# A change to a kernel

A Trainium2 kernel in Tile for eight cores. Each change is traced through the code before it is run; then its result is given, and at the end why.

## The reference

~~~python
import numpy as np
import jax
import jax.numpy as jnp
def _softmax(x, axis=-1):
    return jax.nn.softmax(x, axis=axis)
def _gelu(x):
    return jax.nn.gelu(x, approximate=True)
def _silu(x):
    return jax.nn.silu(x)
def _sigmoid(x):
    return jax.nn.sigmoid(x)
def _layernorm(x, axis=-1, eps=1e-05):
    m = jnp.mean(x, axis=axis, keepdims=True)
    v = jnp.var(x, axis=axis, keepdims=True)
    return (x - m) / jnp.sqrt(v + eps)
def _scatter_add(tgt, idx, src, axis=0):
    return tgt.at[idx].add(src)
def _segment_sum(src, seg, n):
    return jax.ops.segment_sum(src, seg, n)
kernel_name = 'mk_seq_preln_d1_jaxref_r4_f75eec'
def setup_float32(seed: int=0):
    np.random.seed(seed)
    _w = jnp.asarray
    def _L0_attn_setup():
        import jax, jax.numpy as jnp
        import numpy as np
        D_IN = 256
        D_OUT = 256
        key = jax.random.key(0)
        kx, kq, kk, kv = jax.random.split(key, 4)
        x = jax.random.normal(kx, (4, 512, D_IN), dtype=jnp.float32)
        s = 1.0 / np.sqrt(D_IN)
        Wq = jax.random.uniform(kq, (D_IN, D_OUT), jnp.float32, -s, s)
        Wk = jax.random.uniform(kk, (D_IN, D_OUT), jnp.float32, -s, s)
        Wv = jax.random.uniform(kv, (D_IN, D_OUT), jnp.float32, -s, s)
        return {'x': x, 'Wq': Wq, 'Wk': Wk, 'Wv': Wv}
    _L0_attn_in = _L0_attn_setup()
    def _L0_ffn_setup():
        import jax, jax.numpy as jnp
        import numpy as np
        B, S, H = (2, 512, 256)
        E_ROUTED = 8
        TOP_K = 2
        I = 512
        key = jax.random.key(0)
        ks = jax.random.split(key, 9)
        s = 0.02
        return {'x': jax.random.normal(ks[0], (B, S, H), dtype=jnp.float32), 'shared_gate': jax.random.normal(ks[1], (I, H), dtype=jnp.float32) * s, 'shared_up': jax.random.normal(ks[2], (I, H), dtype=jnp.float32) * s, 'shared_down': jax.random.normal(ks[3], (H, I), dtype=jnp.float32) * s, 'gate_w': jax.random.normal(ks[4], (E_ROUTED, H, I), dtype=jnp.float32) * s, 'up_w': jax.random.normal(ks[5], (E_ROUTED, H, I), dtype=jnp.float32) * s, 'down_w': jax.random.normal(ks[6], (E_ROUTED, I, H), dtype=jnp.float32) * s, 'router_w': jax.random.normal(ks[7], (E_ROUTED, H), dtype=jnp.float32) * s, 'routing_bias': jnp.zeros((E_ROUTED,), dtype=jnp.float32)}
    _L0_ffn_in = _L0_ffn_setup()
    _d = {'L0_attn_x': _L0_attn_in['x'], 'L0_attn_Wq': _L0_attn_in['Wq'], 'L0_attn_Wk': _L0_attn_in['Wk'], 'L0_attn_Wv': _L0_attn_in['Wv'], 'L0_ffn_shared_gate': _L0_ffn_in['shared_gate'], 'L0_ffn_shared_up': _L0_ffn_in['shared_up'], 'L0_ffn_shared_down': _L0_ffn_in['shared_down'], 'L0_ffn_gate_w': _L0_ffn_in['gate_w'], 'L0_ffn_up_w': _L0_ffn_in['up_w'], 'L0_ffn_down_w': _L0_ffn_in['down_w'], 'L0_ffn_router_w': _L0_ffn_in['router_w'], 'L0_ffn_routing_bias': _L0_ffn_in['routing_bias']}
    _x0 = _d['L0_attn_x']
    _d['L0_attn_x'] = jax.random.normal(jax.random.fold_in(jax.random.key(0), 1), (8, 512, 256), dtype=_x0.dtype)
    del _x0
    return _d
def reference_float32(L0_attn_x, L0_attn_Wq, L0_attn_Wk, L0_attn_Wv, L0_ffn_shared_gate, L0_ffn_shared_up, L0_ffn_shared_down, L0_ffn_gate_w, L0_ffn_up_w, L0_ffn_down_w, L0_ffn_router_w, L0_ffn_routing_bias):
    def _L0_attn_ref(x, Wq, Wk, Wv):
        import jax, jax.numpy as jnp
        import numpy as np
        D_IN = 256
        D_OUT = 256
        n = x.shape[1]
        q = jnp.einsum('bnd,de->bne', x, Wq)
        k = jnp.einsum('bnd,de->bne', x, Wk)
        v = jnp.einsum('bnd,de->bne', x, Wv)
        scores = jnp.einsum('bqe,bke->bqk', q, k)
        causal = jnp.tril(jnp.ones((n, n), dtype=bool))
        scores = jnp.where(causal, scores, -jnp.inf)
        attn = jax.nn.softmax(scores / jnp.sqrt(jnp.float32(k.shape[-1])), axis=-1)
        return jnp.einsum('bqk,bke->bqe', attn, v)
    def _L0_ffn_ref(x, shared_gate, shared_up, shared_down, gate_w, up_w, down_w, router_w, routing_bias):
        import jax, jax.numpy as jnp
        import numpy as np
        B, S, H = (2, 512, 256)
        E_ROUTED = 8
        TOP_K = 2
        I = 512
        b, s, h = x.shape
        shared = jnp.einsum('bsi,hi->bsh', jax.nn.silu(jnp.einsum('bsh,ih->bsi', x, shared_gate)) * jnp.einsum('bsh,ih->bsi', x, shared_up), shared_down)
        logits = jnp.einsum('bsh,eh->bse', x, router_w) + routing_bias
        probs = jax.nn.sigmoid(logits)
        scores, indices = jax.lax.top_k(probs, TOP_K)
        scores = scores / jnp.sum(scores, axis=-1, keepdims=True)
        t = b * s
        xf = x.reshape(t, h)
        idx = indices.reshape(t, TOP_K)
        sc = scores.reshape(t, TOP_K)
        w = jnp.zeros((t, E_ROUTED), dtype=x.dtype)
        w = w.at[jnp.arange(t)[:, None], idx].add(sc)
        g = jax.nn.silu(jnp.einsum('th,ehi->tei', xf, gate_w))
        u = jnp.einsum('th,ehi->tei', xf, up_w)
        combined = jnp.einsum('tei,eih,te->th', g * u, down_w, w)
        return shared + combined.reshape(b, s, h)
    x = L0_attn_x
    x = x + _L0_attn_ref(_layernorm(x, axis=-1), L0_attn_Wq, L0_attn_Wk, L0_attn_Wv)
    x = x + _L0_ffn_ref(_layernorm(x, axis=-1), L0_ffn_shared_gate, L0_ffn_shared_up, L0_ffn_shared_down, L0_ffn_gate_w, L0_ffn_up_w, L0_ffn_down_w, L0_ffn_router_w, L0_ffn_routing_bias)
    return x
_drawn_inputs = setup_float32
def setup_float32(seed=0):
    import zlib
    import numpy as np
    out = dict(_drawn_inputs(seed))
    spreads = {'L0_ffn_routing_bias': (0.0, 0.8)}
    factors = {'L0_ffn_gate_w': 3.398,
     'L0_ffn_up_w': 3.355,
     'L0_ffn_down_w': 3.355,
     'L0_ffn_router_w': 3.923,
     'L0_ffn_shared_gate': 2.858,
     'L0_ffn_shared_up': 2.692,
     'L0_ffn_shared_down': 2.703}
    for name, (base, spread) in spreads.items():
        noise = np.random.default_rng([zlib.crc32(name.encode()), seed]).standard_normal(out[name].shape)
        drawn = base * np.exp(spread * noise) if base else spread * noise
        out[name] = jnp.asarray(drawn.astype(out[name].dtype))
    for name, factor in factors.items():
        out[name] = (out[name] * factor).astype(out[name].dtype)
    return out
def setup_inputs():
    return {k: jnp.asarray(v).astype(jnp.bfloat16) for k, v in setup_float32(0).items()}
def reference(**inputs):
    out = reference_float32(**{k: v.astype(jnp.float32) for k, v in inputs.items()})
    return jax.tree.map(lambda v: v.astype(jnp.bfloat16), out)
~~~

## The kernel

This version passes the check below.

~~~python
import contextlib
from concourse import bass, dve_ops, mybir
from concourse.libnrt import (
    PhysicalAddress,
    get_dma_mask_from_physical,
    logical_to_physical_core_id,
)
from concourse.masks import make_identity
ALL = ("core_a", "core_b", "hbm")
BF = mybir.dt.bfloat16
F16 = mybir.dt.float16
F32 = mybir.dt.float32
I32 = mybir.dt.int32
U32 = mybir.dt.uint32
ALU = mybir.AluOpType
ACT = mybir.ActivationFunctionType
AX = mybir.AxisListType
ENG = mybir.EngineType
EPS = 1e-5
def input_shard_spec():
    return {"L0_attn_x": (ALL, None, None)}
def kernel(tc, ins, outs):
    nc = tc.nc
    out = outs[0]
    x_d = ins["L0_attn_x"][0].rearrange("(n p) d -> p n d", p=128)
    with contextlib.ExitStack() as es:
        cpool = es.enter_context(tc.sbuf_pool(name="consts", bufs=1))
        wpool = es.enter_context(tc.sbuf_pool(name="weights", bufs=1))
        apool = es.enter_context(tc.sbuf_pool(name="acts", bufs=1))
        tpool = es.enter_context(tc.sbuf_pool(name="tmp", bufs=3))
        psA = es.enter_context(tc.psum_pool(name="psA", bufs=7))
        psR = es.enter_context(tc.psum_pool(name="psR", bufs=1))
        def ps(shape, dt=F32):
            return psA.tile(shape, dt, name="psa", tag="psa")
        x = [apool.tile([128, 2, 256], BF, name=f"x{h}") for h in range(2)]
        nc.sync.dma_start(out=x[0][:], in_=x_d[:, 0:2, :])
        nc.scalar.dma_start(out=x[1][:], in_=x_d[:, 2:4, :])
        wqkv = []
        for i, k in enumerate(("Wq", "Wk", "Wv")):
            t = wpool.tile([128, 2, 256], BF, name=k)
            (nc.scalar if i == 0 else nc.sync).dma_start(out=t[:], in_=ins["L0_attn_" + k].rearrange("(c p) e -> p c e", p=128))
            wqkv.append(t)
        Wq, Wk, Wv = wqkv
        rw = wpool.tile([8, 256], BF, name="rw")
        nc.sync.dma_start(out=rw[:], in_=ins["L0_ffn_router_w"][:, :])
        rb = wpool.tile([1, 8], BF, name="rb")
        nc.sync.dma_start(out=rb[:], in_=ins["L0_ffn_routing_bias"].rearrange("(o e) -> o e", o=1))
        sraw = []
        for k in ("shared_gate", "shared_up"):
            t = wpool.tile([128, 4, 256], BF, name="raw_" + k)
            nc.sync.dma_start(out=t[:], in_=ins["L0_ffn_" + k].rearrange("(c p) h -> p c h", p=128))
            sraw.append(t)
        sdraw = wpool.tile([128, 2, 512], BF, name="raw_sd")
        nc.sync.dma_start(out=sdraw[:], in_=ins["L0_ffn_shared_down"].rearrange("(c p) i -> p c i", p=128))
        gW, uW, dW = [], [], []
        for e in range(8):
            g = wpool.tile([128, 2, 512], BF, name=f"gw{e}")
            u = wpool.tile([128, 2, 512], BF, name=f"uw{e}")
            d = wpool.tile([128, 4, 256], BF, name=f"dw{e}")
            nc.sync.dma_start(out=g[:], in_=ins["L0_ffn_gate_w"][e].rearrange("(c p) i -> p c i", p=128))
            nc.sync.dma_start(out=u[:], in_=ins["L0_ffn_up_w"][e].rearrange("(c p) i -> p c i", p=128))
            nc.sync.dma_start(out=d[:], in_=ins["L0_ffn_down_w"][e].rearrange("(c p) h -> p c h", p=128))
            gW.append(g)
            uW.append(u)
            dW.append(d)
        epsc = cpool.tile([128, 1], F32, name="epsc")
        nc.vector.memset(epsc[:], EPS)
        scr = cpool.tile([128, 1], F32, name="scr")
        warm = cpool.tile([128, 512], BF, name="warm")
        nc.vector.memset(warm[:], 0.0)
        ident = cpool.tile([128, 128], BF, name="ident")
        make_identity(nc, ident[:])
        identh = cpool.tile([128, 128], F16, name="identh")
        nc.gpsimd.tensor_copy(identh[:], ident[:])
        cmask = cpool.tile([128, 128], BF, name="cmask")
        nc.gpsimd.memset(cmask[:], 0.0)
        nc.gpsimd.affine_select(
            out=cmask[:], in_=cmask[:], compare_op=ALU.is_ge, fill=1e30,
            base=0, pattern=[[-1, 128]], channel_multiplier=1,
        )
        mhalf = cpool.tile([128, 2], F32, name="mhalf")
        nc.gpsimd.memset(mhalf[:], -0.5)
        ones = cpool.tile([128, 128], BF, name="ones")
        nc.gpsimd.memset(ones[:], 1.0)
        tri = cpool.tile([128, 128], BF, name="tri")
        nc.gpsimd.affine_select(
            out=tri[:], in_=ones[:], compare_op=ALU.is_gt, fill=0.0,
            base=0, pattern=[[1, 128]], channel_multiplier=-1,
        )
        def iota(name, shape, pattern, dt, base=0, mult=0):
            t = cpool.tile(shape, dt, name=name)
            nc.gpsimd.iota(t[:], pattern=pattern, base=base, channel_multiplier=mult, allow_small_or_imprecise_dtypes=True)
            return t
        iota8 = iota("iota8", [128, 2, 2, 8], [[0, 4], [1, 8]], F32)
        iota2s = iota("iota2s", [128, 512], [[2, 512]], F16)
        iotat = iota("iotat", [128, 256], [[1, 256]], F16)
        slotid = iota("slotid", [128, 4], [[128, 4]], F32, mult=1)
        lowc = cpool.tile([1, 16], F32, name="lowc")
        nc.gpsimd.memset(lowc[:, 0:8], 1.0)
        nc.gpsimd.memset(lowc[:, 8:16], 0.0)
        tidw, wtp, xsp, yp = [], [], [], []
        for h in range(2):
            t = iota(f"tidw{h}", [128, 2, 9], [[128, 2], [0, 9]], F16, mult=1)
            tidw.append(t)
            t = cpool.tile([128, 2, 9], F32, name=f"wtp{h}")
            nc.gpsimd.memset(t[:], 0.0)
            wtp.append(t)
            t = apool.tile([128, 2, 768], BF, name=f"xsp{h}")
            nc.gpsimd.memset(t[:, :, 512:768], 0.0)
            xsp.append(t)
            yp.append(apool.tile([128, 2, 768], BF, name=f"yp{h}"))
        ybuf = []
        for i in range(2):
            t = apool.tile([128, 2, 256], BF, name=f"ybuf{i}")
            nc.gpsimd.memset(t[:], 0.0)
            ybuf.append(t)
        es.enter_context(tc.manual_schedule(engines={ENG.PE, ENG.Activation, ENG.DVE}))
        pw = ps([128, 512])
        for i in range(8):
            nc.tensor.matmul(pw[:], lhsT=warm[:, 0:128], rhs=warm[:], start=True, stop=True, skip_group_check=True)
        Rt = psR.tile([128, 2, 128], F32, name="R", tag="R")
        R = [Rt[:, h, :] for h in range(2)]
        qT = apool.tile([128, 2, 512], BF, name="qT")
        kT = apool.tile([128, 2, 512], BF, name="kT")
        V = [apool.tile([128, 2, 256], BF, name=f"V{h}") for h in range(2)]
        rT = wpool.tile([128, 2, 8], BF, name="rT")
        x2 = [apool.tile([128, 2, 256], F32, name=f"x2{h}") for h in range(2)]
        xh = [apool.tile([128, 2, 256], F16, name=f"xh{h}") for h in range(2)]
        xT = [apool.tile([128, 2, 256], F16, name=f"xT{h}") for h in range(2)]
        sg = wpool.tile([128, 2, 512], BF, name="sg")
        su = wpool.tile([128, 2, 512], BF, name="su")
        sd = wpool.tile([128, 4, 256], BF, name="sd")
        hS = [apool.tile([128, 4, 256], BF, name=f"hS{h}") for h in range(2)]
        yo = [apool.tile([128, 2, 256], BF, name=f"yo{h}") for h in range(2)]
        act_copy, dve_copy = nc.scalar.copy, nc.vector.tensor_copy
        st = [apool.tile([128, 2, 6], F32, name=f"st{h}") for h in range(2)]
        mv = [apool.tile([128, 2, 2], F32, name=f"mv{h}") for h in range(2)]
        rs = [apool.tile([128, 2], F32, name=f"rs{h}") for h in range(2)]
        xn = [apool.tile([128, 2, 256], BF, name=f"xn{h}") for h in range(2)]
        xnT = [apool.tile([128, 2, 256], BF, name=f"xnT{h}") for h in range(2)]
        def ln_stats(h, n):
            nc.vector.bn_stats(st[h][:, n, :], x[h][:, n, :])
            nc.vector.bn_aggr(mv[h][:, n, :], st[h][:, n, :])
        def ln_root(h):
            nc.scalar.activation(rs[h][:], mv[h][:, :, 1], ACT.Sqrt, bias=epsc[:])
        def ln_norm(h):
            nc.vector.reciprocal(rs[h][:], rs[h][:])
            for n in range(2):
                nc.vector.tensor_scalar(out=xn[h][:, n, :], in0=x[h][:, n, :], scalar1=mv[h][:, n, 0:1], scalar2=rs[h][:, n : n + 1],
                                        op0=ALU.subtract, op1=ALU.mult)
        def ln_T(h):
            p = ps([128, 2, 256], BF)
            for n in range(2):
                for c in range(2):
                    nc.tensor.transpose(p[:, c, n * 128 : (n + 1) * 128], xn[h][:, n, c * 128 : (c + 1) * 128], ident[:])
            dve_copy(xnT[h][:], p[:])
        def proj(W, h):
            p = ps([128, 2, 256])
            for e in range(2):
                for c in range(2):
                    if W is Wv:
                        nc.tensor.matmul(p[:, e, :], lhsT=xnT[h][:, c, e * 128 : (e + 1) * 128], rhs=Wv[:, c, :], start=c == 0, stop=c == 1)
                    else:
                        nc.tensor.matmul(p[:, e, :], lhsT=W[:, c, e * 128 : (e + 1) * 128], rhs=xnT[h][:, c, :], start=c == 0, stop=c == 1)
            return p
        def q_evac(p, h, on_act):
            dst = qT[:, :, h * 256 : (h + 1) * 256]
            if on_act:
                nc.scalar.activation(dst, p[:], ACT.Copy, scale=-1.0 / 16)
            else:
                nc.vector.tensor_scalar(out=dst, in0=p[:], scalar1=-1.0 / 16, scalar2=None, op0=ALU.mult)
        S, m, P, rsum, ri, PT = {}, {}, {}, {}, {}, {}
        def scores(i):
            w = (i + 1) * 128
            S[i] = ps([128, 512])
            for e in range(2):
                nc.tensor.matmul(S[i][:, :w], lhsT=qT[:, e, i * 128 : w], rhs=kT[:, e, :w], start=e == 0, stop=False, skip_group_check=True)
            nc.tensor.matmul(S[i][:, i * 128 : w], lhsT=ident[:], rhs=cmask[:], start=False, stop=True, skip_group_check=True)
        def rowmax(i):
            m[i] = tpool.tile([128, 1], F32, name="m")
            nc.vector.tensor_reduce(m[i][:], S[i][:, : (i + 1) * 128], axis=AX.X, op=ALU.min)
        def expo(i):
            w = (i + 1) * 128
            P[i] = tpool.tile([128, 512], BF, name="P")
            rsum[i] = tpool.tile([128, 1], F32, name="rsum")
            nc.scalar.activation(P[i][:, :w], S[i][:, :w], ACT.Exp, bias=m[i][:], scale=-1.0, accum_out=rsum[i][:])
        def p_T(i):
            pt = ps([128, 512], BF)
            for j in range(i + 1):
                nc.tensor.transpose(pt[:, j * 128 : (j + 1) * 128], P[i][:, j * 128 : (j + 1) * 128], ident[:])
            S[i] = pt
        def p_evac(i):
            w = (i + 1) * 128
            PT[i] = tpool.tile([128, 512], BF, name="PT")
            dve_copy(PT[i][:, :w], S[i][:, :w])
            ri[i] = tpool.tile([128, 1], F32, name="ri")
            nc.vector.reciprocal(ri[i][:], rsum[i][:])
        def pv(i):
            o = ps([128, 256])
            for j in range(i + 1):
                nc.tensor.matmul(o[:], lhsT=PT[i][:, j * 128 : (j + 1) * 128], rhs=V[j // 2][:, j % 2, :], start=j == 0, stop=j == i)
            P[i] = o
        st2 = [apool.tile([128, 2, 6], F32, name=f"st2{h}") for h in range(2)]
        mv2 = [apool.tile([128, 2, 2], F32, name=f"mv2{h}") for h in range(2)]
        rs2 = [apool.tile([128, 2], F32, name=f"rs2{h}") for h in range(2)]
        def resid(i):
            h, n = i // 2, i % 2
            nc.vector.scalar_tensor_tensor(out=x2[h][:, n, :], in0=P[i][:], scalar=ri[i][:], in1=x[h][:, n, :], op0=ALU.mult, op1=ALU.add)
            nc.vector.bn_stats(st2[h][:, n, :], x2[h][:, n, :])
            nc.vector.bn_aggr(mv2[h][:, n, :], st2[h][:, n, :])
        def ln2_root(h):
            nc.vector.tensor_scalar(out=rs2[h][:], in0=mv2[h][:, :, 1], scalar1=EPS, scalar2=None, op0=ALU.add)
            nc.gpsimd.tensor_tensor(out=rs2[h][:], in0=rs2[h][:], in1=mhalf[:], op=ALU.pow)
        def ln2_norm(h):
            for n in range(2):
                nc.vector.tensor_scalar(out=xh[h][:, n, :], in0=x2[h][:, n, :], scalar1=mv2[h][:, n, 0:1], scalar2=rs2[h][:, n : n + 1],
                                        op0=ALU.subtract, op1=ALU.mult)
        def ln2_T(h):
            p = ps([128, 2, 256], F16)
            for n in range(2):
                for c in range(2):
                    nc.tensor.transpose(p[:, c, n * 128 : (n + 1) * 128], xh[h][:, n, c * 128 : (c + 1) * 128], identh[:])
            dve_copy(xT[h][:], p[:])
        def logits(h):
            for n in range(2):
                lg = R[h][:, n * 8 : (n + 1) * 8]
                nc.tensor.matmul(lg, lhsT=ones[0:1, :], rhs=rb[:], start=True, stop=False, skip_group_check=True)
                for c in range(2):
                    nc.tensor.matmul(lg, lhsT=xT[h][:, c, n * 128 : (n + 1) * 128], rhs=rT[:, c, :], start=False, stop=c == 1, skip_group_check=True)
            ex[h] = apool.tile([128, 2, 8], F32, name=f"ex{h}")
            nc.scalar.activation(ex[h][:], R[h][:, 0:16].rearrange("p (n e) -> p n e", n=2), ACT.Exp, scale=-1.0)
        ex, mx, og, mif, ci, pos, sm, df, Pd, vals, swt, dds = ({} for _ in range(12))
        def topk(h):
            pr = tpool.tile([128, 2, 8], F32, name="pr")
            nc.vector.tensor_scalar(out=ex[h][:], in0=ex[h][:], scalar1=1.0, scalar2=None, op0=ALU.add)
            nc.vector.reciprocal(pr[:], ex[h][:])
            mx[h] = apool.tile([128, 2, 8], F32, name=f"mx{h}")
            mi = tpool.tile([128, 2, 8], U32, name="mi")
            for n in range(2):
                nc.vector.max(mx[h][:, n, :], pr[:, n, :])
            for n in range(2):
                nc.vector.max_index(mi[:, n, :], mx[h][:, n, :], pr[:, n, :])
            mif = tpool.tile([128, 2, 2], F32, name="mif")
            dve_copy(mif[:], mi[:, :, 0:2])
            og[h] = apool.tile([128, 2, 2, 16], BF, name=f"og{h}")
            mb = mif[:].unsqueeze(3).to_broadcast([128, 2, 2, 8])
            nc.vector.tensor_tensor(out=og[h][:, :, :, 8:16], in0=iota8[:], in1=mb, op=ALU.is_gt)
            nc.vector.tensor_tensor(out=og[h][:, :, :, 0:8], in0=iota8[:], in1=mb, op=ALU.is_equal)
        def ranks(h):
            o = og[h]
            for n in range(2):
                rk = R[h][:, 32 + n * 8 : 40 + n * 8]
                for q in range(4):
                    nc.tensor.matmul(rk, lhsT=ones[:], rhs=o[:, q // 2, q % 2, 8:16], start=q == 0, stop=False, skip_group_check=True)
                if n:
                    for k in range(2):
                        nc.tensor.matmul(rk, lhsT=ones[:], rhs=o[:, 0, k, 0:8], start=False, stop=False, skip_group_check=True)
                for k in range(2):
                    nc.tensor.matmul(rk, lhsT=tri[:], rhs=o[:, n, k, 0:8], start=False, stop=k == 1, skip_group_check=True)
            cnt = R[h][:, 16:32]
            for q in range(4):
                nc.tensor.matmul(cnt, lhsT=ones[:], rhs=o[:, q // 2, q % 2, :], start=q == 0, stop=q == 3, skip_group_check=True)
        def positions(h):
            pm = tpool.tile([128, 2, 2, 8], F32, name="pm")
            rkb = R[h][:, 32:48].rearrange("p (n e) -> p n e", n=2).unsqueeze(2).to_broadcast([128, 2, 2, 8])
            nc.vector.tensor_tensor(out=pm[:], in0=og[h][:, :, :, 0:8], in1=rkb, op=ALU.mult)
            pos = tpool.tile([128, 2, 2], F32, name="pos")
            nc.vector.tensor_reduce(pos[:], pm[:], axis=AX.X, op=ALU.add)
            sm[h] = apool.tile([128, 2], F32, name=f"smp{h}")
            df[h] = apool.tile([128, 2], F32, name=f"dfp{h}")
            nc.vector.scalar_tensor_tensor(out=sm[h][:], in0=pos[:, :, 0], scalar=-1.0, in1=pos[:, :, 1], op0=ALU.mult, op1=ALU.subtract)
            nc.vector.tensor_tensor(out=df[h][:], in0=pos[:, :, 0], in1=pos[:, :, 1], op=ALU.subtract)
            nc.vector.scalar_tensor_tensor(out=df[h][:], in0=df[h][:], scalar=-1.0, in1=df[h][:], op0=ALU.mult, op1=ALU.max)
            dds[h] = []
            for n in range(2):
                dd = tpool.tile([128, 512], F16, name="dd")
                nc.scalar.activation(dd[:], iota2s[:], ACT.Abs, bias=sm[h][:, n : n + 1])
                dds[h].append(dd)
            ci[h] = apool.tile([1, 16], I32, name=f"ci{h}")
            nc.vector.tensor_tensor(out=ci[h][:], in0=R[h][0:1, 16:32], in1=lowc[:], op=ALU.max)
        def onehots(h):
            Pd[h] = apool.tile([128, 2, 512], F16, name=f"Pd{h}")
            for n in range(2):
                nc.vector.tensor_scalar(out=Pd[h][:, n, :], in0=dds[h][n][:], scalar1=df[h][:, n : n + 1], scalar2=None, op0=ALU.is_equal)
        def dispatch(h):
            for c in range(2):
                p = ps([128, 512])
                for n in range(2):
                    nc.tensor.matmul(p[:], lhsT=xh[h][:, n, c * 128 : (c + 1) * 128], rhs=Pd[h][:, n, :], start=n == 0, stop=n == 1)
                (dve_copy if c else act_copy)(xsp[h][:, c, 0:512], p[:])
            why = "counts and prefix sums of 512 one-hot rows, clamped from below on the vector engine"
            _, ns = nc.values_load_multi_w_load_instructions(ci[h][:, 0:8], engines=[ENG.PE, ENG.Activation, ENG.DVE], min_val=1, max_val=256,
                                                             skip_runtime_bounds_check_because=why)
            _, offs = nc.values_load_multi_w_load_instructions(ci[h][:, 8:16], engines=[ENG.DVE, ENG.Pool], min_val=0, max_val=512,
                                                               skip_runtime_bounds_check_because=why)
            vals[h] = (ns, offs)
        def choice_weights(h):
            s2 = tpool.tile([128, 2], F32, name="s2")
            nc.vector.tensor_tensor(out=s2[:], in0=mx[h][:, :, 0], in1=mx[h][:, :, 1], op=ALU.add)
            nc.vector.reciprocal(s2[:], s2[:])
            wk = tpool.tile([128, 2, 2], F32, name="wk")
            nc.vector.tensor_tensor(out=wk[:], in0=mx[h][:, :, 0:2], in1=s2[:].unsqueeze(2).to_broadcast([128, 2, 2]), op=ALU.mult)
            ow = tpool.tile([128, 2, 2, 8], F32, name="ow")
            nc.vector.tensor_tensor(out=ow[:], in0=og[h][:, :, :, 0:8], in1=wk[:].unsqueeze(3).to_broadcast([128, 2, 2, 8]), op=ALU.mult)
            nc.vector.tensor_tensor(out=wtp[h][:, :, 1:9], in0=ow[:, :, 0, :], in1=ow[:, :, 1, :], op=ALU.add)
            nc.vector.tensor_tensor(out=tidw[h][:, :, 1:9], in0=wtp[h][:, :, 1:9], in1=wtp[h][:, :, 0:8], op=ALU.subtract)
            for s in range(4):
                for n in range(2):
                    nc.tensor.matmul(R[h][:, 64 + s * 9 : 73 + s * 9], lhsT=Pd[h][:, n, s * 128 : (s + 1) * 128], rhs=tidw[h][:, n, :],
                                     start=n == 0, stop=n == 1, skip_group_check=True)
        def slot_weights(h):
            ge = tpool.tile([128, 4, 8], F32, name="ge")
            nc.vector.tensor_tensor(out=ge[:], in0=slotid[:].unsqueeze(2).to_broadcast([128, 4, 8]),
                                    in1=R[h][:, 24:32].unsqueeze(1).to_broadcast([128, 4, 8]), op=ALU.is_ge)
            sl = R[h][:, 64:100].rearrange("p (s e) -> p s e", s=4)
            nc.vector.tensor_tensor(out=ge[:], in0=ge[:], in1=sl[:, :, 1:9], op=ALU.mult)
            sw = tpool.tile([128, 4], F32, name="sw")
            nc.vector.tensor_reduce(sw[:], ge[:], axis=AX.X, op=ALU.add)
            tok = tpool.tile([128, 4], F32, name="tok")
            dve_copy(tok[:], sl[:, :, 0])
            swt[h] = apool.tile([128, 4, 256], BF, name=f"Pw{h}")
            for s in range(4):
                nc.vector.tensor_scalar(out=swt[h][:, s, :], in0=iotat[:], scalar1=tok[:, s : s + 1], scalar2=sw[:, s : s + 1],
                                        op0=ALU.is_equal, op1=ALU.mult)
        def shared_T(k, eng):
            if k < 4:
                src, dst, c = sraw[k // 2], (sg, su)[k // 2], k % 2
                p = ps([128, 512], BF)
                for i in range(4):
                    nc.tensor.transpose(p[:, i * 128 : (i + 1) * 128], src[:, i, c * 128 : (c + 1) * 128], ident[:])
                eng(dst[:, c, :], p[:])
            else:
                i2 = k - 4
                p = ps([128, 2, 256], BF)
                for i in range(2):
                    for c in range(2):
                        nc.tensor.transpose(p[:, i, c * 128 : (c + 1) * 128],
                                            sdraw[:, c, (2 * i2 + i) * 128 : (2 * i2 + i + 1) * 128], ident[:])
                eng(sd[:, 2 * i2 : 2 * i2 + 2, :], p[:])
        def shared_up(h, a):
            pg = ps([128, 2, 256])
            pu = ps([128, 2, 256])
            for p, W in ((pg, sg), (pu, su)):
                for b in range(2):
                    it = 2 * a + b
                    for c in range(2):
                        nc.tensor.matmul(p[:, b, :], lhsT=W[:, c, it * 128 : (it + 1) * 128], rhs=xT[h][:, c, :], start=c == 0, stop=c == 1)
            sgt = tpool.tile([128, 2, 256], BF, name="sgt")
            nc.scalar.activation(sgt[:], pg[:], ACT.Silu)
            nc.vector.tensor_tensor(out=hS[h][:, 2 * a : 2 * a + 2, :], in0=sgt[:], in1=pu[:], op=ALU.mult)
        cr = {}
        for eng in (nc.scalar, nc.vector, nc.tensor):
            cr[eng] = tuple(eng.to_reg(v) for v in (1, 2, 256))
        shp = {}
        xsb, hTb = {}, {}
        def dims(eng, *pairs):
            one = cr[eng][0]
            return list(pairs) + [(one, one)] * (4 - len(pairs))
        def shapes(h, e):
            n = vals[h][0][e]
            z = (h * 8 + e) % 4
            pe = nc.tensor.shape_register(z)
            nc.tensor.move_shape([pe], [dims(nc.tensor, (cr[nc.tensor][0], n))])
            one, two, w256 = cr[nc.scalar]
            ai, ao = nc.scalar.shape_register(2 * z), nc.scalar.shape_register(2 * z + 1)
            nc.scalar.move_shape([ai, ao], [dims(nc.scalar, (one, n), (w256, two)), dims(nc.scalar, (one, n), (n, two))])
            one, two, w256 = cr[nc.vector]
            vi, vo = nc.vector.shape_register(2 * z), nc.vector.shape_register(2 * z + 1)
            nc.vector.move_shape([vi, vo], [dims(nc.vector, (one, n), (w256, two)), dims(nc.vector, (one, n * 2))])
            shp[h, e] = (pe, ai, ao, vi, vo)
        def xs_copy(h, e):
            xs = tpool.tile([128, 2, 256], BF, name="xs", bufs=4)
            eng = nc.vector if e == 0 else nc.gpsimd
            eng.tensor_copy(xs[:], xsp[h][:, :, bass.ds(vals[h][1][e], 256)])
            xsb[h, e] = xs
        def gate_up(h, e):
            pe, ai, ao, vi, vo = shp[h, e]
            xs = xsb[h, e]
            hT = tpool.tile([128, 4, 256], BF, name="hT")
            hTb[h, e] = hT
            for a in range(2):
                pg = ps([128, 2, 256])
                pu = ps([128, 2, 256])
                for p, W in ((pg, gW[e]), (pu, uW[e])):
                    for b in range(2):
                        it = 2 * a + b
                        for c in range(2):
                            nc.tensor.matmul(p[:, b, :].shape_from_register(pe), lhsT=W[:, c, it * 128 : (it + 1) * 128],
                                             rhs=xs[:, c, :].shape_from_register(pe), start=c == 0, stop=c == 1, skip_group_check=True)
                sgt = tpool.tile([128, 512], BF, name="sge")
                nc.scalar.activation(sgt[:].rearrange("p (b n) -> p b n", b=2).shape_from_register(ao), pg[:].shape_from_register(ai), ACT.Silu)
                nc.vector.custom_op(dve_ops.TENSOR_MUL_SAT, out=hT[:, 2 * a : 2 * a + 2, :].shape_from_register(vi),
                                    in0=pu[:].shape_from_register(vi), in1=sgt[:].shape_from_register(vo), s0=3.4e38, s1=-3.4e38)
        def down(h, e):
            pe, ai, ao, vi, vo = shp[h, e]
            py = ps([128, 2, 256])
            for c in range(2):
                for it in range(4):
                    nc.tensor.matmul(py[:, c, :].shape_from_register(pe), lhsT=dW[e][:, it, c * 128 : (c + 1) * 128],
                                     rhs=hTb[h, e][:, it, :].shape_from_register(pe), start=it == 0, stop=it == 3, skip_group_check=True)
            yb = ybuf[e % 2]
            nc.scalar.activation(yb[:].shape_from_register(ai), py[:].shape_from_register(ai), ACT.Copy)
            dve_copy(yp[h][:, :, bass.ds(vals[h][1][e], 256)], yb[:])
        om = {}
        def out_shared(h, n):
            o = ps([128, 256])
            for it in range(4):
                nc.tensor.matmul(o[:], lhsT=hS[h][:, it, n * 128 : (n + 1) * 128], rhs=sd[:, it, :], start=it == 0, stop=False)
            om[h, n] = o
        def y_T(h):
            ys = tpool.tile([128, 4, 256], BF, name="ys")
            for a in range(2):
                p = ps([128, 2, 256], BF)
                for b in range(2):
                    for c in range(2):
                        s = 2 * a + b
                        nc.tensor.transpose(p[:, b, c * 128 : (c + 1) * 128], yp[h][:, c, s * 128 : (s + 1) * 128], ident[:])
                (act_copy if a else dve_copy)(ys[:, 2 * a : 2 * a + 2, :], p[:])
            om[h] = ys
        def out_routed(h, n):
            o = om[h, n]
            for s in range(4):
                nc.tensor.matmul(o[:], lhsT=swt[h][:, s, n * 128 : (n + 1) * 128], rhs=om[h][:, s, :], start=False, stop=s == 3)
            nc.vector.tensor_tensor(out=yo[h][:, n, :], in0=o[:], in1=x2[h][:, n, :], op=ALU.add)
        ln_stats(0, 0)
        ln_stats(0, 1)
        ln_root(0)
        ln_stats(1, 0)
        ln_norm(0)
        ln_stats(1, 1)
        ln_root(1)
        nc.scalar.activation(scr[:], epsc[:], ACT.Exp)
        ln_T(0)
        ln_norm(1)
        pq0 = proj(Wq, 0)
        q_evac(pq0, 0, True)
        pk0 = proj(Wk, 0)
        ln_T(1)
        act_copy(kT[:, :, 0:256], pk0[:])
        pq1 = proj(Wq, 1)
        q_evac(pq1, 1, False)
        pk1 = proj(Wk, 1)
        act_copy(kT[:, :, 256:512], pk1[:])
        scores(0)
        scores(1)
        pv0 = proj(Wv, 0)
        rowmax(0)
        expo(0)
        rowmax(1)
        expo(1)
        dve_copy(V[0][:], pv0[:])
        scores(2)
        scores(3)
        p_T(0)
        p_evac(0)
        p_T(1)
        p_evac(1)
        rowmax(2)
        expo(2)
        pv(0)
        pv(1)
        pv1 = proj(Wv, 1)
        act_copy(V[1][:], pv1[:])
        rowmax(3)
        resid(0)
        resid(1)
        ln2_root(0)
        expo(3)
        p_T(2)
        p_evac(2)
        pr_ = ps([128, 2, 8], BF)
        for c in range(2):
            nc.tensor.transpose(pr_[:, c, :], rw[:, c * 128 : (c + 1) * 128], ident[0:8, 0:8])
        act_copy(rT[:], pr_[:])
        p_T(3)
        p_evac(3)
        ln2_norm(0)
        ln2_T(0)
        pv(2)
        logits(0)
        pv(3)
        resid(2)
        topk(0)
        shared_T(0, act_copy)
        ranks(0)
        resid(3)
        ln2_root(1)
        positions(0)
        shared_T(1, act_copy)
        shared_T(2, act_copy)
        ln2_norm(1)
        onehots(0)
        ln2_T(1)
        logits(1)
        dispatch(0)
        shapes(0, 0)
        xs_copy(0, 0)
        shared_T(3, act_copy)
        shared_T(4, dve_copy)
        shared_T(5, dve_copy)
        topk(1)
        shared_up(0, 0)
        ranks(1)
        shared_up(0, 1)
        positions(1)
        gate_up(0, 0)
        for e in range(1, 8):
            shapes(0, e)
            xs_copy(0, e)
            gate_up(0, e)
            down(0, e - 1)
            if e == 1:
                onehots(1)
            elif e == 2:
                choice_weights(0)
            elif e == 3:
                slot_weights(0)
            elif e == 4:
                choice_weights(1)
            elif e == 5:
                slot_weights(1)
            elif e == 6:
                dispatch(1)
                shapes(1, 0)
                xs_copy(1, 0)
        shared_up(1, 0)
        down(0, 7)
        shared_up(1, 1)
        gate_up(1, 0)
        for e in range(1, 8):
            shapes(1, e)
            xs_copy(1, e)
            gate_up(1, e)
            down(1, e - 1)
            if e == 1:
                y_T(0)
            elif e == 2:
                out_shared(0, 0)
                out_routed(0, 0)
            elif e == 3:
                out_shared(0, 1)
                out_routed(0, 1)
        out_shared(1, 0)
        out_shared(1, 1)
        down(1, 7)
        y_T(1)
        out_routed(1, 0)
        out_routed(1, 1)
        recv = [apool.tile([128, 8, 2, 256], BF, name="recv0")] + [apool.tile([128, 8, 256], BF, name=f"recv{i}") for i in (1, 2)]
        dst = out.rearrange("r (n p) d -> p r n d", p=128)
        def send(cc, i):
            sem = cc.sems[i]
            src = yo[0][:] if i == 0 else yo[1][:, i - 1, :]
            rows = dst[:, :, 0:2, :] if i == 0 else dst[:, :, i + 1, :]
            for arm in tc.SwitchCoreId([ENG.Pool, ENG.SP], n=128):
                rank = arm.logical % 8
                base = arm.logical - rank
                if rank:
                    tgt = logical_to_physical_core_id(base)
                    pa = PhysicalAddress.from_phys(tgt)
                    cc.remote_dma(recv[i][:, rank], src, remote_sem=sem, pid=pa.pnc, routing_id=pa.rid,
                                  dma_engine_mask=get_dma_mask_from_physical(int(arm), tgt))
                else:
                    me = int(arm)
                    total = sum(
                        get_dma_mask_from_physical(logical_to_physical_core_id(base + r), me).bit_count() for r in range(1, 8)
                    )
                    nc.sync.dma_start(out=rows[:, 0], in_=src)
                    cc.wait_entry_barrier(synchronizes=[recv[i][:]])
                    cc.wait_inc(sem, total, acquire=[recv[i][:]])
                    for n in range(2 if i == 0 else 1):
                        piece, got = (rows[:, 1:8, n, :], recv[i][:, 1:8, n, :]) if i == 0 else (rows[:, 1:8], recv[i][:, 1:8])
                        nc.sync.dma_start(out=piece, in_=got)
        with tc.collective(replica_groups=[list(range(8))], shared_outs=[r[:] for r in recv], sems=3) as cc:
            for i in range(3):
                send(cc, i)
~~~

## The check

Each version is built for the chip and then run in the instruction-level simulator with its race detector on. The run must end, and the outputs must be finite and agree with the reference within bounds. A version can fail by a data race, a semaphore race, a deadlock, NaN or inf, wrong values, a read of memory that it has not written, or a refusal by the build. The simulator fills memory that was never written with NaN and refuses most reads of bytes that still belong to an earlier tile. Tile gives a tile its slot at its first write; tiles of one tag take their slots in the order in which the code first writes them, while other ready work may be reordered; a deadlock over slots is found when the kernel is built.

## Change 1, to the kernel above

~~~diff
--- before.py
+++ after.py
@@ -115,9 +115,10 @@
             nc.gpsimd.memset(t[:], 0.0)
             ybuf.append(t)
         es.enter_context(tc.manual_schedule(engines={ENG.PE, ENG.Activation, ENG.DVE}))
-        pw = ps([128, 512])
-        for i in range(8):
-            nc.tensor.matmul(pw[:], lhsT=warm[:, 0:128], rhs=warm[:], start=True, stop=True, skip_group_check=True)
+        def warm_up(k, w=256):
+            pw = ps([128, 512])
+            for i in range(k):
+                nc.tensor.matmul(pw[:, :w], lhsT=warm[:, 0:128], rhs=warm[:, :w], start=True, stop=True, skip_group_check=True)
         Rt = psR.tile([128, 2, 128], F32, name="R", tag="R")
         R = [Rt[:, h, :] for h in range(2)]
         qT = apool.tile([128, 2, 512], BF, name="qT")
@@ -189,10 +190,11 @@
             for j in range(i + 1):
                 nc.tensor.transpose(pt[:, j * 128 : (j + 1) * 128], P[i][:, j * 128 : (j + 1) * 128], ident[:])
             S[i] = pt
-        def p_evac(i):
+        def p_evac(i, eng):
             w = (i + 1) * 128
             PT[i] = tpool.tile([128, 512], BF, name="PT")
-            dve_copy(PT[i][:, :w], S[i][:, :w])
+            eng(PT[i][:, :w], S[i][:, :w])
+        def p_sum(i):
             ri[i] = tpool.tile([128, 1], F32, name="ri")
             nc.vector.reciprocal(ri[i][:], rsum[i][:])
         def pv(i):
@@ -206,8 +208,12 @@
         def resid(i):
             h, n = i // 2, i % 2
             nc.vector.scalar_tensor_tensor(out=x2[h][:, n, :], in0=P[i][:], scalar=ri[i][:], in1=x[h][:, n, :], op0=ALU.mult, op1=ALU.add)
+        def ln2_stats(i):
+            h, n = i // 2, i % 2
             nc.vector.bn_stats(st2[h][:, n, :], x2[h][:, n, :])
-            nc.vector.bn_aggr(mv2[h][:, n, :], st2[h][:, n, :])
+        def ln2_aggr(h):
+            for n in range(2):
+                nc.vector.bn_aggr(mv2[h][:, n, :], st2[h][:, n, :])
         def ln2_root(h):
             nc.vector.tensor_scalar(out=rs2[h][:], in0=mv2[h][:, :, 1], scalar1=EPS, scalar2=None, op0=ALU.add)
             nc.gpsimd.tensor_tensor(out=rs2[h][:], in0=rs2[h][:], in1=mhalf[:], op=ALU.pow)
@@ -215,6 +221,11 @@
             for n in range(2):
                 nc.vector.tensor_scalar(out=xh[h][:, n, :], in0=x2[h][:, n, :], scalar1=mv2[h][:, n, 0:1], scalar2=rs2[h][:, n : n + 1],
                                         op0=ALU.subtract, op1=ALU.mult)
+        def ln2_norm_act(h):
+            nm = tpool.tile([128, 2], F32, name="nm")
+            nc.vector.scalar_tensor_tensor(out=nm[:], in0=mv2[h][:, :, 0], scalar=-1.0, in1=rs2[h][:], op0=ALU.mult, op1=ALU.mult)
+            for n in range(2):
+                nc.scalar.activation(xh[h][:, n, :], x2[h][:, n, :], ACT.Identity, bias=nm[:, n : n + 1], scale=rs2[h][:, n : n + 1])
         def ln2_T(h):
             p = ps([128, 2, 256], F16)
             for n in range(2):
@@ -229,7 +240,7 @@
                     nc.tensor.matmul(lg, lhsT=xT[h][:, c, n * 128 : (n + 1) * 128], rhs=rT[:, c, :], start=False, stop=c == 1, skip_group_check=True)
             ex[h] = apool.tile([128, 2, 8], F32, name=f"ex{h}")
             nc.scalar.activation(ex[h][:], R[h][:, 0:16].rearrange("p (n e) -> p n e", n=2), ACT.Exp, scale=-1.0)
-        ex, mx, og, mif, ci, pos, sm, df, Pd, vals, swt, dds = ({} for _ in range(12))
+        ex, mx, og, mif, ci, pos, sm, df, Pd, vals, swt, dds, sl, sws, ges, s2s = ({} for _ in range(16))
         def topk(h):
             pr = tpool.tile([128, 2, 8], F32, name="pr")
             nc.vector.tensor_scalar(out=ex[h][:], in0=ex[h][:], scalar1=1.0, scalar2=None, op0=ALU.add)
@@ -238,10 +249,14 @@
             mi = tpool.tile([128, 2, 8], U32, name="mi")
             for n in range(2):
                 nc.vector.max(mx[h][:, n, :], pr[:, n, :])
+            s2 = apool.tile([128, 2], F32, name=f"s2{h}")
+            nc.vector.tensor_tensor(out=s2[:], in0=mx[h][:, :, 0], in1=mx[h][:, :, 1], op=ALU.add)
+            s2s[h] = s2
             for n in range(2):
                 nc.vector.max_index(mi[:, n, :], mx[h][:, n, :], pr[:, n, :])
             mif = tpool.tile([128, 2, 2], F32, name="mif")
             dve_copy(mif[:], mi[:, :, 0:2])
+            nc.vector.reciprocal(s2[:], s2[:])
             og[h] = apool.tile([128, 2, 2, 16], BF, name=f"og{h}")
             mb = mif[:].unsqueeze(3).to_broadcast([128, 2, 2, 8])
             nc.vector.tensor_tensor(out=og[h][:, :, :, 8:16], in0=iota8[:], in1=mb, op=ALU.is_gt)
@@ -278,6 +293,9 @@
                 dds[h].append(dd)
             ci[h] = apool.tile([1, 16], I32, name=f"ci{h}")
             nc.vector.tensor_tensor(out=ci[h][:], in0=R[h][0:1, 16:32], in1=lowc[:], op=ALU.max)
+            ges[h] = apool.tile([128, 4, 8], F32, name=f"ge{h}")
+            nc.vector.tensor_tensor(out=ges[h][:], in0=slotid[:].unsqueeze(2).to_broadcast([128, 4, 8]),
+                                    in1=R[h][:, 24:32].unsqueeze(1).to_broadcast([128, 4, 8]), op=ALU.is_ge)
         def onehots(h):
             Pd[h] = apool.tile([128, 2, 512], F16, name=f"Pd{h}")
             for n in range(2):
@@ -295,33 +313,28 @@
                                                                skip_runtime_bounds_check_because=why)
             vals[h] = (ns, offs)
         def choice_weights(h):
-            s2 = tpool.tile([128, 2], F32, name="s2")
-            nc.vector.tensor_tensor(out=s2[:], in0=mx[h][:, :, 0], in1=mx[h][:, :, 1], op=ALU.add)
-            nc.vector.reciprocal(s2[:], s2[:])
             wk = tpool.tile([128, 2, 2], F32, name="wk")
-            nc.vector.tensor_tensor(out=wk[:], in0=mx[h][:, :, 0:2], in1=s2[:].unsqueeze(2).to_broadcast([128, 2, 2]), op=ALU.mult)
+            nc.gpsimd.tensor_tensor(out=wk[:], in0=mx[h][:, :, 0:2], in1=s2s[h][:].unsqueeze(2).to_broadcast([128, 2, 2]), op=ALU.mult)
             ow = tpool.tile([128, 2, 2, 8], F32, name="ow")
-            nc.vector.tensor_tensor(out=ow[:], in0=og[h][:, :, :, 0:8], in1=wk[:].unsqueeze(3).to_broadcast([128, 2, 2, 8]), op=ALU.mult)
-            nc.vector.tensor_tensor(out=wtp[h][:, :, 1:9], in0=ow[:, :, 0, :], in1=ow[:, :, 1, :], op=ALU.add)
-            nc.vector.tensor_tensor(out=tidw[h][:, :, 1:9], in0=wtp[h][:, :, 1:9], in1=wtp[h][:, :, 0:8], op=ALU.subtract)
+            nc.gpsimd.tensor_tensor(out=ow[:], in0=og[h][:, :, :, 0:8], in1=wk[:].unsqueeze(3).to_broadcast([128, 2, 2, 8]), op=ALU.mult)
+            nc.gpsimd.tensor_tensor(out=wtp[h][:, :, 1:9], in0=ow[:, :, 0, :], in1=ow[:, :, 1, :], op=ALU.add)
+            nc.gpsimd.tensor_tensor(out=tidw[h][:, :, 1:9], in0=wtp[h][:, :, 1:9], in1=wtp[h][:, :, 0:8], op=ALU.subtract)
+        def slot_info(h):
             for s in range(4):
                 for n in range(2):
                     nc.tensor.matmul(R[h][:, 64 + s * 9 : 73 + s * 9], lhsT=Pd[h][:, n, s * 128 : (s + 1) * 128], rhs=tidw[h][:, n, :],
                                      start=n == 0, stop=n == 1, skip_group_check=True)
-        def slot_weights(h):
-            ge = tpool.tile([128, 4, 8], F32, name="ge")
-            nc.vector.tensor_tensor(out=ge[:], in0=slotid[:].unsqueeze(2).to_broadcast([128, 4, 8]),
-                                    in1=R[h][:, 24:32].unsqueeze(1).to_broadcast([128, 4, 8]), op=ALU.is_ge)
-            sl = R[h][:, 64:100].rearrange("p (s e) -> p s e", s=4)
-            nc.vector.tensor_tensor(out=ge[:], in0=ge[:], in1=sl[:, :, 1:9], op=ALU.mult)
+            sl[h] = apool.tile([128, 4, 9], F32, name=f"sl{h}")
+            dve_copy(sl[h][:], R[h][:, 64:100].rearrange("p (s e) -> p s e", s=4))
+            ge = ges[h]
+            nc.gpsimd.tensor_tensor(out=ge[:], in0=ge[:], in1=sl[h][:, :, 1:9], op=ALU.mult)
             sw = tpool.tile([128, 4], F32, name="sw")
             nc.vector.tensor_reduce(sw[:], ge[:], axis=AX.X, op=ALU.add)
-            tok = tpool.tile([128, 4], F32, name="tok")
-            dve_copy(tok[:], sl[:, :, 0])
             swt[h] = apool.tile([128, 4, 256], BF, name=f"Pw{h}")
-            for s in range(4):
-                nc.vector.tensor_scalar(out=swt[h][:, s, :], in0=iotat[:], scalar1=tok[:, s : s + 1], scalar2=sw[:, s : s + 1],
-                                        op0=ALU.is_equal, op1=ALU.mult)
+            sws[h] = sw
+        def slot_weights(h, s):
+            nc.vector.tensor_scalar(out=swt[h][:, s, :], in0=iotat[:], scalar1=sl[h][:, s, 0:1], scalar2=sws[h][:, s : s + 1],
+                                    op0=ALU.is_equal, op1=ALU.mult)
         def shared_T(k, eng):
             if k < 4:
                 src, dst, c = sraw[k // 2], (sg, su)[k // 2], k % 2
@@ -369,7 +382,7 @@
             nc.vector.move_shape([vi, vo], [dims(nc.vector, (one, n), (w256, two)), dims(nc.vector, (one, n * 2))])
             shp[h, e] = (pe, ai, ao, vi, vo)
         def xs_copy(h, e):
-            xs = tpool.tile([128, 2, 256], BF, name="xs", bufs=4)
+            xs = tpool.tile([128, 2, 256], BF, name="xs", bufs=8)
             eng = nc.vector if e == 0 else nc.gpsimd
             eng.tensor_copy(xs[:], xsp[h][:, :, bass.ds(vals[h][1][e], 256)])
             xsb[h, e] = xs
@@ -422,6 +435,7 @@
             for s in range(4):
                 nc.tensor.matmul(o[:], lhsT=swt[h][:, s, n * 128 : (n + 1) * 128], rhs=om[h][:, s, :], start=False, stop=s == 3)
             nc.vector.tensor_tensor(out=yo[h][:, n, :], in0=o[:], in1=x2[h][:, n, :], op=ALU.add)
+        warm_up(8, 512)
         ln_stats(0, 0)
         ln_stats(0, 1)
         ln_root(0)
@@ -430,13 +444,16 @@
         ln_stats(1, 1)
         ln_root(1)
         nc.scalar.activation(scr[:], epsc[:], ACT.Exp)
+        warm_up(3)
         ln_T(0)
+        warm_up(5)
         ln_norm(1)
         pq0 = proj(Wq, 0)
         q_evac(pq0, 0, True)
         pk0 = proj(Wk, 0)
         ln_T(1)
         act_copy(kT[:, :, 0:256], pk0[:])
+        warm_up(3)
         pq1 = proj(Wq, 1)
         q_evac(pq1, 1, False)
         pk1 = proj(Wk, 1)
@@ -450,59 +467,70 @@
         expo(1)
         dve_copy(V[0][:], pv0[:])
         scores(2)
+        p_T(0)
         scores(3)
-        p_T(0)
-        p_evac(0)
         p_T(1)
-        p_evac(1)
-        rowmax(2)
-        expo(2)
+        p_evac(0, dve_copy)
+        p_evac(1, dve_copy)
+        p_sum(0)
+        p_sum(1)
         pv(0)
         pv(1)
         pv1 = proj(Wv, 1)
         act_copy(V[1][:], pv1[:])
+        rowmax(2)
+        expo(2)
+        resid(0)
+        ln2_stats(0)
+        resid(1)
+        ln2_stats(1)
+        ln2_aggr(0)
+        ln2_root(0)
+        p_T(2)
+        p_evac(2, act_copy)
         rowmax(3)
-        resid(0)
-        resid(1)
-        ln2_root(0)
         expo(3)
-        p_T(2)
-        p_evac(2)
+        p_sum(2)
         pr_ = ps([128, 2, 8], BF)
         for c in range(2):
             nc.tensor.transpose(pr_[:, c, :], rw[:, c * 128 : (c + 1) * 128], ident[0:8, 0:8])
         act_copy(rT[:], pr_[:])
+        pv(2)
         p_T(3)
-        p_evac(3)
+        p_evac(3, act_copy)
+        p_sum(3)
+        shared_T(0, act_copy)
         ln2_norm(0)
         ln2_T(0)
-        pv(2)
+        resid(2)
+        pv(3)
+        shared_T(1, act_copy)
         logits(0)
-        pv(3)
-        resid(2)
+        ln2_stats(2)
+        resid(3)
         topk(0)
-        shared_T(0, act_copy)
+        shared_T(2, act_copy)
+        shared_T(3, act_copy)
         ranks(0)
-        resid(3)
+        ln2_stats(3)
+        ln2_aggr(1)
         ln2_root(1)
         positions(0)
-        shared_T(1, act_copy)
-        shared_T(2, act_copy)
-        ln2_norm(1)
+        ln2_norm_act(1)
         onehots(0)
+        shared_T(4, act_copy)
+        shared_T(5, act_copy)
+        dispatch(0)
         ln2_T(1)
         logits(1)
-        dispatch(0)
+        nc.scalar.activation(scr[:], epsc[:], ACT.Silu)
         shapes(0, 0)
         xs_copy(0, 0)
-        shared_T(3, act_copy)
-        shared_T(4, dve_copy)
-        shared_T(5, dve_copy)
+        shared_up(0, 0)
+        shared_up(0, 1)
         topk(1)
-        shared_up(0, 0)
         ranks(1)
-        shared_up(0, 1)
-        positions(1)
+        choice_weights(0)
         gate_up(0, 0)
         for e in range(1, 8):
             shapes(0, e)
@@ -510,19 +538,19 @@
             gate_up(0, e)
             down(0, e - 1)
             if e == 1:
+                positions(1)
+            elif e == 2:
                 onehots(1)
-            elif e == 2:
-                choice_weights(0)
+                slot_info(0)
+                choice_weights(1)
             elif e == 3:
-                slot_weights(0)
-            elif e == 4:
-                choice_weights(1)
-            elif e == 5:
-                slot_weights(1)
-            elif e == 6:
                 dispatch(1)
                 shapes(1, 0)
                 xs_copy(1, 0)
+            elif e == 5:
+                slot_info(1)
+            if e >= 4:
+                slot_weights(0, e - 4)
         shared_up(1, 0)
         down(0, 7)
         shared_up(1, 1)
@@ -540,6 +568,8 @@
             elif e == 3:
                 out_shared(0, 1)
                 out_routed(0, 1)
+            if e >= 4:
+                slot_weights(1, e - 4)
         out_shared(1, 0)
         out_shared(1, 1)
         down(1, 7)
~~~

### Trace

1. Hunks in order.
 - `warm_up(k, w)` replaces the eight inline matmuls: tag `psa`, `warm`.
 - `p_evac(i, eng)` is split from `p_sum(i)`: tags `PT`, `ri`.
 - `resid` is split into `resid`, `ln2_stats` and `ln2_aggr`.
 - `ln2_norm_act` is new: tag `nm`, writes `xh[h]` on ScalarE.
 - The dictionary list grows from 12 to 16 names. `s2` moves into `topk`, `ge` into `positions`.
 - `choice_weights` moves to Pool. `slot_info` and a per-slot `slot_weights(h, s)` replace the old pair, with a new SBUF tile `sl[h]`.
 - `xs` goes from 4 to 8 buffers.
 - The schedule is reordered. In the first expert loop `dispatch(1)`, `shapes(1, 0)` and `xs_copy(1, 0)` move from e == 6 to e == 3.

2. PSUM slots of `psa` (seven). Could a reordered writer wait for a reader behind it? Counts of tiles whose last reader is still ahead:
 - `scores(0)`, `scores(1)`, `pv0`: three.
 - S2, pt0, S3, pt1 after `p_T(1)`: four.
 - After both `p_evac`: S2, S3. Then `pv(0)`, `pv(1)`, `pv1` make five.
 - `expo(2)` frees S2 and the two `resid` calls free the outputs before `p_T(2)`.
 - `pv(2)` with pt3: two; `shared_T(0)` and `ln2_T(0)` come and go beside it.
 - Expert loop: two in `gate_up`, one in `down`, at most one or two `out_shared` tiles beside them.
 The maximum is five of seven, and every release precedes its claim in program order. A warm-up tile is touched by TensorE alone. No cycle.

3. Names overwritten in dictionaries. `p_T(i)` replaces `S[i]`; `rowmax(i)` and `expo(i)` stand before it for i = 0, 1, 2 and 3. `pv(i)` replaces `P[i]` after `p_T(i)` has read it; `pv(2)` precedes `p_T(3)`, but that reads `P[3]`, which is still the exponentials. Consistent.

4. Three-buffer tags. `ri[3]` reuses `ri[0]`, last read in `resid(0)`, which precedes `p_sum(3)`. `rsum[3]` needs `p_sum(0)`, before `expo(3)`. `PT[3]` needs `pv(0)`. The fourth `dd`, in `positions(1)`, needs `onehots(0)`, issued before the loop. `sw` and `wk` have two tiles each. All are free in time.

5. LayerNorm 2. `ln2_stats(0)`, `ln2_stats(1)`, then `ln2_aggr(0)` and `ln2_root(0)`: both rows of `st2[0]` are written first. For h = 1, `resid(2)`, `ln2_stats(2)`, `resid(3)`, `ln2_stats(3)` precede `ln2_aggr(1)`. `ln2_norm_act` forms `-mean*rs` in `nm` and Identity gives `rs*x - mean*rs`, the same value as the subtract and multiply. `xh[1]` is complete before `ln2_T(1)`.

6. Pool operands. The Trainium skill says GpSimd has no PSUM access. `choice_weights` reads `mx`, `s2s`, `og`, `wk`, `ow`, `wtp`, all SBUF. The `ge` multiply reads `sl[h][:, :, 1:9]`, which `dve_copy(sl[h][:], R[h][:, 64:100]...)` first moved to SBUF. `s2` has its sum and reciprocal in `topk`. Column 0 of `wtp` and `tidw` is set at the start. Legal and written.

7. The bank of `Rt`. A matmul with start clears the written-bits of the whole bank on the 32-partition quadrants its output touches, here all four. Do groups interleave? `logits`, `ranks` and `slot_info` each finish one group before the next start, on TensorE in program order. Finished sums lose bits, not data. `ges[h]` reads columns 24:32 after `ranks(h)`. Nothing is lost.

8. Order of the routing work. `choice_weights(0)` follows `topk(0)`; `slot_info(0)` at e == 2 follows `onehots(0)`. `positions(1)` at e == 1, `onehots(1)` at e == 2, `dispatch(1)` at e == 3, `slot_info(1)` at e == 5. `slot_weights(0, 0..3)` runs at e = 4..7, before `out_routed(0, 0)`; `slot_weights(1, 0..3)` at e = 4..7 of the second loop, before `out_routed(1, 0)`. All writers come first.

9. `xs` slots. First writes: (0,0), (0,1), (0,2), (0,3), (1,0), (0,4), (0,5), (0,6), (0,7). The ninth needs a tile released by a finished `gate_up`; (1,0) keeps one slot until after the loop. Eight are enough. The growth is 4 KiB, with no total near the limit.

10. Shape registers. `z = (h * 8 + e) % 4`, and `shapes` writes PE register z, and ScalarE and VectorE registers 2z and 2z+1, by `move_shape`. Is a register rewritten between its `shapes` and its use?
 - First trip: `shapes(0, 0)` z = 0, `shapes(0, 1)` z = 1; `down(0, 0)` reads z = 0 at e = 1. Good.
 - Middle trip, e == 3: `shapes(0, 3)` z = 3, then `shapes(1, 0)`: (8+0)%4 = 0. Register 0 gets n(1,0); the earlier z = 0 user finished at e = 1.
 - e == 4: `shapes(0, 4)`: 4%4 = 0. Register 0 is rewritten with n(0,4).
 - e = 5, 6, 7: z = 1, 2, 3. Nothing restores register 0.
 - After the loop `gate_up(1, 0)` takes `pe, ai, ao, vi, vo = shp[1, 0]`, handles to registers 0, 0/1 and 0/1. They hold n(0,4). `down(1, 0)` in the next loop reads the same, since `shapes(1, 1)` writes z = 1.
 Formerly `shapes(1, 0)` stood at e == 6, followed only by `shapes(0, 7)` with z = 3, so register 0 survived.

11. What the wrong count does. All three engines use the same n(0,4), so no unwritten region is read inside the expert. If n(0,4) >= n(1,0), extra columns land past the expert's range, and later experts overwrite them, because each 256-wide copy into `yp` starts at its own offset. If n(0,4) < n(1,0), columns n(0,4)..n(1,0)-1 of `ybuf[0]` keep an earlier expert's output or the initial zeros. `dve_copy(yp[h][:, :, bass.ds(...)], yb[:])` then copies them as results. They are finite and belong to other tokens.

12. Is the shortfall met? Each core has its own tokens, so eight pairs of counts are compared. Counts average 512/8 = 64 and are shifted by `routing_bias` with spread 0.8. If expert 4 is clearly favoured over expert 0, every core may escape; otherwise some core is short by a number of tokens. The drawn bias cannot be formed by hand.

13. Scalar registers. `values_load` for half 1 now runs while more of half 0's values are live. The Trainium skill does not say how many registers an engine has, so no finding rests on this.

14. Weighing. Slots, PSUM groups, operands and the moved routing reads hold. The one fault is certain in code: `shapes(0, 4)` overwrites the registers that `shapes(1, 0)` filled. Its effect depends on the counts and gives stale but finite expert outputs. The forecast is wrong values, with a pass left open if expert 4 outnumbers expert 0 on every core.

Verdict before the run: it gives wrong values (chance of passing: 24 in 100).

### Result

The version gave wrong values.

~~~text
AssertionError: relative error 1.786072e-01 > 2e-2
assert 0.1786072120933579 < 0.02
~~~

## Trying a fix

Step 10 found it. The relative error 1.786072e-01 against 2e-2 is what counts n(0,4) in shape register 0 produce when `gate_up(1, 0)` and `down(1, 0)` read it. The repair writes `shapes(1, 0)` after `down(0, 4)`, the last reader of `shapes(0, 4)`.

~~~diff
--- before.py
+++ after.py
@@ -546,8 +546,9 @@
             elif e == 3:
                 dispatch(1)
-                shapes(1, 0)
                 xs_copy(1, 0)
             elif e == 5:
                 slot_info(1)
+            elif e == 6:
+                shapes(1, 0)
             if e >= 4:
                 slot_weights(0, e - 4)
~~~

At e == 6 `down(0, 4)` is already issued, and only `shapes(0, 7)` with z = 3 follows before `gate_up(1, 0)`, so register 0 keeps n(1,0) until `down(1, 0)`. The early `dispatch(1)` and `xs_copy(1, 0)` stay. The count values of half 1 live no longer than they already did for e = 1 to 7. No space is added. The residual risk is a second numerical fault hidden by the first; none shows in the moved routing code. Chance of passing: 92 in 100.

The patched version passed the check.

The pass confirms that moving `shapes(1, 0)` closes the fault; the patched version was not run on a chip. It is a cure: `gate_up(1, 0)` and `down(1, 0)` now read their own count. Only the early placement of `shapes(1, 0)` is given up; `dispatch(1)` and `xs_copy(1, 0)` stay at `e == 3`. The `e == 5` branch would serve too, since `down(0, 4)` is issued just before it.

## Why change 1 failed

The rule comes from the code: a shape register holds the last `move_shape` written to it, and `shp[h, e]` keeps only handles, so a handle is good until the next `shapes` with the same z. Before the change the place of `shapes(1, 0)` at `e == 6` kept that true through `down(1, 0)`.

A chip executing these register writes in the same order would compute with the same wrong count; not run.

The trace in hindsight. The forecast was right, by the right cause. Step 10 decided it. Step 2's maximum of five holds on a recount: `pv1` is claimed while S2, S3 and the two `pv` outputs are still to be read, and everywhere else in program order the count is smaller.

The result settles step 12's doubt, that counts might hide the fault: the error exceeded the bound. Step 13's doubt about scalar registers is settled for the build and simulator by the patched version, which keeps the early `dispatch(1)`. The last sentence of step 11 holds for the columns of an earlier expert; the initial zeros that the step also names belong to no token.

To carry over. When a change moves a call that fills a rotating register, list every later call that fills the same index up to the last use of its handle, and check that no use of the handle it replaces is still to come; here a rotation of four was crossed by `shapes(0, 4)`.
